# A change to a kernel

A Trainium2 kernel in raw Bass. Each change is traced through the code before it is run; then its result is given, and at the end why.

## The inputs

From the reference program:

~~~python
kernel_name = 'mk_adaln_ffn_d2_seqx_r4_f7fab0'
~~~

The reference program's inputs, by name, type and shape:

~~~text
x: float32 [8, 256, 256]
itok_B_0_2: int32 [8]
itok_B_0_8: int32 [8]
L0_cond_Wi0: float32 [5, 256, 1024]
L0_cond_Wi1: float32 [5, 256, 1024]
L0_cond_Wo: float32 [5, 1024, 256]
L0_cond_sWi0: float32 [256, 1024]
L0_cond_sWi1: float32 [256, 1024]
L0_cond_sWo: float32 [1024, 256]
L0_cond_g0: float32 [512, 256]
L0_cond_g1: float32 [256, 2]
L0_ffn_ln_gamma: float32 [256]
L0_ffn_ln_beta: float32 [256]
L0_ffn_router_w: float32 [8, 256]
L0_ffn_gate_up_w: float32 [8, 1024, 256]
L0_ffn_down_w: float32 [8, 256, 512]
L1_cond_W1: float32 [10, 256, 64]
L1_cond_b1: float32 [10, 64]
L1_cond_W2: float32 [10, 64, 256]
L1_cond_b2: float32 [10, 256]
L1_cond_gamma: float32 [10, 256]
L1_cond_beta: float32 [10, 256]
L1_ffn_w1: float32 [1024, 256]
L1_ffn_b1: float32 [1024]
L1_ffn_w2: float32 [256, 1024]
L1_ffn_b2: float32 [256]
~~~

## The kernel

This version passes the check below. Parts that the changes do not touch are left out, as marked.

~~~python
from contextlib import ExitStack
import numpy as np
import concourse.bass as bass
from concourse import mybir
P = 128
F32, F16, BF16, I32 = mybir.dt.float32, mybir.dt.float16, mybir.dt.bfloat16, mybir.dt.int32
ALU = mybir.AluOpType
ACT = mybir.ActivationFunctionType
AX = mybir.AxisListType.X
SX, SW = 16.0, 1024.0
SH = 256.0
SN, SE, SHE = 8.0, 256.0, 64.0
MAGIC = 1.5 * 2.0 ** 23
def hold(eng, reg, sem, value, met):
    if isinstance(value, int):
        eng.wait_ge(sem, value)
# ... lines 17 to 19 left out
    eng.wait_ge(sem, reg)
def linker(eng, sem, base=0):
    n = [0]
    def link(ins, reg=None, met=None):
        n[0] += 1
        ins.then_inc(sem, 1)
        if reg is None:
            eng.wait_ge(sem, base + n[0])
        else:
            hold(eng, reg, sem, base + n[0], met)
    link.n = n
    return link
def build(nc, x, xT, itokA, itokC, Wi0, Wi1, Wo, sWi0, sWi1, sWo, g0, g1T, gamma0, beta0, routerT, guT, dnT,
          cW1, cb1T, cW2, cb2, cgamma, cbeta, w1T, b1T, w2T, b2, out, stop=None):
    NB, S, D = x.shape
    TOK = NB * S
    NT = TOK // P
    TB = S // P
    KD = D // P
    NEA, _, F = Wi0.shape
    FC = F // P
    PAIRS = FC // 2
    NP = 2 * PAIRS
    E, _, F2 = guT.shape
    FE = F2 // 2
    KE = FE // P
    NL, _, A = cW1.shape
# ... lines 47 to 49 left out
    assert (D, F, S, FE, NBLK % UNR) == (256, 1024, 256, 512, 0)
# ... lines 51 to 53 left out
    with ExitStack() as ctx:
# ... lines 55 to 58 left out
        def sem(name):
            return ctx.enter_context(nc.semaphore(name))
        xb_sb = sb("xb_sb", [P, TB, D])
        xt_area = sb("xt_area", [P, 2 * KD * TOK], F16)
        moe_area = sb("moe_area", [P, 2 * (KD * E * F2 + KE * E * D)], F16)
        ffn_area = sb("ffn_area", [P, 4 * (KD * F * 2 + FC * D) // 1], F16)
        stage = sb("stage", [P, 2, KD * F])
        gelu_g = sb("gelu_g", [P, 2, S])
        hid = sb("hid", [P, 2, S])
        hid_hl = sb("hid_hl", [P, 2, 2, 2, S], F16)
        S_out = sb("S_out", [P, TB, D])
        E_out = sb("E_out", [P, TB, D])
        XN = sb("XN", [P, TB, D])
        xnT = sb("xnT", [P, KD, S])
# ... lines 73 to 75 left out
        rw_sb = sb("rw_sb", [P, KD, E])
        LG = sb("LG", [P, NT, E])
# ... lines 78 to 82 left out
        rev_e = sb("rev_e", [P, E])
# ... lines 84 to 97 left out
        ng, nd = KD * E * F2, KE * E * D
        GUh = moe_area[:, 0:ng].rearrange("p (k e f) -> p k e f", k=KD, e=E)
        GUl = moe_area[:, ng:2 * ng].rearrange("p (k e f) -> p k e f", k=KD, e=E)
        DNh = moe_area[:, 2 * ng:2 * ng + nd].rearrange("p (k e d) -> p k e d", k=KE, e=E)
        DNl = moe_area[:, 2 * ng + nd:].rearrange("p (k e d) -> p k e d", k=KE, e=E)
# ... lines 103 to 106 left out
        early = moe_area[:, ng:].bitcast(F32)
        xT_in = early[:, 0:KD * TOK].rearrange("p (u k n) -> p u k n", u=4, k=KD)
        sW_in = early[:, KD * TOK:KD * TOK + 3 * nw].rearrange("p (j v) -> p j v", j=3)
        halves = [pb(f"psum_half{i}", [P, 4, 512]) for i in range(2)]
        pG = [halves[0][:, i, :] for i in range(2)]
        pL = [halves[0][:, 2 + i, :] for i in range(2)]
        pD = halves[1][:, 0:2, :]
        pM, pR = halves[1][:, 2, :], halves[1][:, 3, :]
        x_in = [sem(f"x_in{u}") for u in range(4)]
        w_in = [sem(f"w_in{u}") for u in range(6)]
# ... lines 117 to 123 stand in the diff
        gt_done, hg_done, wb_done, xnt_done, log_done = (sem(n) for n in (
            "gt_done", "hg_done", "wb_done", "xnt_done", "log_done"))
        gTc_done, dlt_done, w_done, y_done, bn_done, nrm_done, xnTc_done, lg_done = (sem(n) for n in (
            "gTc_done", "dlt_done", "w_done", "y_done", "bn_done", "nrm_done", "xnTc_done", "lg_done"))
# ... lines 128 to 144 stand in the diff
                hi, lo = (ffn_w(1, 4 + q)[:, h * half:(h + 1) * half, :] for q in range(2))
                return src, hi, lo, SW, 0, 3 * i + 2
            if u < 8:
                h = u - 6
                src = stage[:, 1, :].rearrange("p (k f) -> p k f", k=KD)[:, :, h * 512:h * 512 + 512]
                hi, lo = (w[:, :, bass.ds(i, 1), h * 512:h * 512 + 512] for w in (GUh, GUl))
                return src, hi, lo, SE, 1, 2 * i + 2
            src = stage[:, 0, 0:KE * D].rearrange("p (k d) -> p k d", k=KE)
# ... lines 153 to 160 stand in the diff
            j, h = u // 2, u % 2
            if j < 2:
                src = sW_in[:, j, :].rearrange("p (k f) -> p k f", k=KD)[:, :, h * 512:h * 512 + 512]
                hi, lo = (ffn_w(0, 2 * j + q)[:, :, h * 512:h * 512 + 512] for q in range(2))
            else:
                src = sW_in[:, j, :].rearrange("p (c d) -> p c d", c=FC)[:, h * 4:h * 4 + 4, :]
                hi, lo = (ffn_w(0, 4 + q)[:, h * 4:h * 4 + 4, :] for q in range(2))
            return src, hi, lo, SW, w_in[u]
        def flat3(ap):
            return ap.rearrange("p k e f -> p k (e f)") if len(ap.shape) == 4 else ap
        with nc.Block() as blk:
            @blk.sync
            def _(sp):
# ... lines 174 to 182 stand in the diff
                                         xT_v[u, :, k]).then_inc(x_in[u], 16)
                    else:
                        j, h = u // 2, u % 2
                        if j < 2:
                            w = (sWi0, sWi1)[j].rearrange("(k p) f -> p k f", p=P)[:, :, h * 512:h * 512 + 512]
# ... lines 188 to 191 left out
                        sp.dma_start(dst, w).then_inc(w_in[u], 16)
                sp.dma_start(g0_sb[:, :, :], g0.rearrange("(c p) d -> p c d", p=P)).then_inc(gate_in, 16)
                sp.dma_start(g1_row, g1T.rearrange("(a j) d -> a j d", a=1)).then_inc(gate_in, 16)
                sp.dma_start(rw_sb[:, :, :], routerT.rearrange("(k p) e -> p k e", p=P)).then_inc(gate_in, 16)
# ... lines 196 to 221 stand in the diff
                    if not first:
                        sp.wait_ge(res_stored, g * 16)
                        sp.wait_ge(xn_stored, g * 16)
                    sp.dma_start(xb_sb[:, :, :], x.rearrange("b (t p) d -> p b t d", p=P)[:, bass.ds(g, 1)]
                                 ).then_inc(xb_in, 16)
                def store_xn(g):
                    sp.wait_ge(res_done, g + 1)
                    sp.dma_start(res_dram.rearrange("(b t p) d -> p b t d", t=TB, p=P)[:, bass.ds(g, 1)],
                                 xb_sb[:, :, :]).then_inc(res_stored, 16)
# ... lines 231 to 242 stand in the diff
            @blk.gpsimd
            def _(pool):
                link = linker(pool, consts)
                link(nc.gpsimd.memset(ident[:, :], 0.0))
# ... lines 247 to 258 left out
                link(nc.gpsimd.iota(rev_e[:, :], pattern=[[-1, E]], base=E, channel_multiplier=0,
                                    allow_small_or_imprecise_dtypes=True))
                assert link.n[0] == 10
                pool.wait_ge(small_in, 32)
                def gate(g):
                    lk = linker(pool, pool_link, g * POOL_LINKS)
                    pool.wait_ge(dlt_done, g + 1)
                    nc.gpsimd.tensor_tensor(ex2, ebase, dl2, ALU.pow).then_inc(ex_done, 1)
                    pool.wait_ge(y_done, g + 1)
                    pool.wait_ge(xb_in, g * 16 + 16)
                    xb = xb_sb[:, :, :]
                    nc.gpsimd.tensor_tensor(xb, xb, XN[:, :, :], ALU.add).then_inc(res_done, 1)
                    pool.wait_ge(bn_done, g + 1)
                    lk(nc.gpsimd.tensor_tensor(vpe, mv[:, :, 1], eps2, ALU.add))
                    nc.gpsimd.tensor_tensor(rstd, vpe, mhalf, ALU.pow).then_inc(rstd_done, 1)
                    pool.wait_ge(nrm_done, g + 1)
                    gb = gam[:, :].unsqueeze(1).to_broadcast([P, TB, D])
                    bb = bet[:, :].unsqueeze(1).to_broadcast([P, TB, D])
                    lk(nc.gpsimd.tensor_tensor(XN[:, :, :], XN[:, :, :], gb, ALU.mult))
                    nc.gpsimd.tensor_tensor(XN[:, :, :], XN[:, :, :], bb, ALU.add).then_inc(xn_ready, 1)
                    assert lk.n[0] == POOL_LINKS
                gate(0)
                with pool.Fori(1, NB) as g:
# ... lines 282 to 325 stand in the diff
                    dve.wait_ge(dn_done, count)
                    nc.vector.tensor_scalar(dst[:, :, :], pD[:, :, 0:D], 1.0 / (SH * SW), None,
                                            ALU.mult).then_inc(ev_done, 1)
                def gate(slot, g, lk):
                    if slot == 1:
                        dve.wait_ge(gt_done, g + 1)
                        nc.vector.tensor_copy(gT, pR[:, 0:4]).then_inc(gTc_done, 1)
                    if slot == 2:
                        dve.wait_ge(hg_done, g + 1)
                        for j in range(2):
                            lk(nc.vector.scalar_tensor_tensor(junk_row, pR[0:1, 0:D], 0.0, g1_row[:, j, :],
                                                              ALU.max, ALU.mult, accum_out=logit2[:, j:j + 1]))
                        lk(nc.vector.tensor_reduce(mx1, logit2, AX, ALU.max))
                        nc.vector.tensor_scalar(dl2, logit2, mx1, None, ALU.subtract).then_inc(dlt_done, 1)
                    if slot == 3:
                        dve.wait_ge(ex_done, g + 1)
                        lk(nc.vector.tensor_reduce(sm1, ex2, AX, ALU.add))
                        lk(nc.vector.reciprocal(rs1, sm1))
                        nc.vector.tensor_scalar(w2row, ex2, rs1, None, ALU.mult).then_inc(w_done, 1)
                    if slot == 4:
                        dve.wait_ge(wb_done, g + 1)
                        lk(nc.vector.tensor_copy(wbc, pR[:, 0:2]))
                        lk(nc.vector.tensor_scalar(S_out[:, :, :], S_out[:, :, :], wbc[:, 1:2], None, ALU.mult))
                        dve.wait_ge(xb_in, g * 16 + 16)
                        nc.vector.scalar_tensor_tensor(XN[:, :, :], E_out[:, :, :], wbc[:, 0:1], S_out[:, :, :],
                                                       ALU.mult, ALU.add).then_inc(y_done, 1)
                    if slot == 5:
                        dve.wait_ge(y_done, g + 1)
                        lk(nc.vector.bn_stats(bst[:, 0, :], XN[:, 0, :]))
                        lk(nc.vector.bn_stats(bst[:, 1, :], XN[:, 1, :]), held, (consts, 10))
                        lk(nc.vector.bn_aggr(mv[:, 0, :], bst[:, 0, :]), held, (consts, 10))
                        nc.vector.bn_aggr(mv[:, 1, :], bst[:, 1, :]).then_inc(bn_done, 1)
                    if slot == 6:
                        dve.wait_ge(rstd_done, g + 1)
                        dve.wait_ge(res_done, g + 1)
                        dve.wait_ge(bn_done, g + 1)
                        for t in range(TB):
                            r = nc.vector.tensor_scalar(XN[:, t, :], XN[:, t, :], mv[:, t, 0:1], rstd[:, t:t + 1],
                                                        ALU.subtract, ALU.mult)
# ... lines 365 to 418 stand in the diff
            def _(pe):
# ... lines 420 to 429 stand in the diff
                        for bank, j in ((pG[q], 0), (pL[q], 2)):
                            o = bank[:, c * S:(c + 1) * S]
                            wh, wl = ffn_w(s, j), ffn_w(s, j + 1)
                            for k in range(KD):
                                nc.tensor.matmul(o, wh[:, k, f], XTh[:, k, tok], start=(k == 0), stop=False)
                                nc.tensor.matmul(o, wh[:, k, f], XTl[:, k, tok], start=False, stop=False)
                                last = nc.tensor.matmul(o, wl[:, k, f], XTh[:, k, tok], start=False,
                                                        stop=(k == KD - 1))
                    last.then_inc(up_done, 1)
                def down(i, p):
                    q, s = p % 2, p // PAIRS
                    n = i * NP + p
                    pe.wait_ge(hl_done, n + 1)
                    if p == 0 and not (isinstance(i, int) and i == 0):
# ... lines 444 to 450 stand in the diff
                        for c in range(2):
                            f = 2 * (p % PAIRS) + c
                            hh, hl = hid_hl[:, q, 0, c, ts], hid_hl[:, q, 1, c, ts]
                            nc.tensor.matmul(pD[:, t, 0:D], hh, woh[:, f, :],
                                             start=(p % PAIRS == 0 and c == 0), stop=False)
                            nc.tensor.matmul(pD[:, t, 0:D], hh, wol[:, f, :], start=False, stop=False)
                            last = nc.tensor.matmul(pD[:, t, 0:D], hl, woh[:, f, :], start=False,
                                                    stop=(p % PAIRS == PAIRS - 1 and c == 1))
                    last.then_inc(dn_done, 1)
                def gate(step, g):
                    if step == "columns":
                        pe.wait_ge(ev_done, g * 2 + 2)
                        for c in range(2 * KD):
                            src = (E_out if c < KD else S_out)[0:1, 0, (c % KD) * P:(c % KD + 1) * P]
                            last = nc.tensor.matmul(pR[:, c:c + 1], src, ones[0:1, 0:1], start=True, stop=True)
                        last.then_inc(gt_done, 1)
                    if step == "hidden":
                        pe.wait_ge(gTc_done, g + 1)
                        for c in range(2 * KD):
                            last = nc.tensor.matmul(pR[0:1, 0:D], gT[:, c:c + 1], g0_sb[:, c, :],
                                                    start=(c == 0), stop=(c == 2 * KD - 1))
                        last.then_inc(hg_done, 1)
                    if step == "weights":
                        pe.wait_ge(w_done, g + 1)
                        nc.tensor.matmul(pR[:, 0:2], ones[0:1, :], w2row, start=True, stop=True).then_inc(wb_done, 1)
                    if step == "transpose":
# ... lines 477 to 514 stand in the diff
        onehot_slot = xt_area[:, :].bitcast(F32).rearrange("p (a m) -> p a m", a=NA)
        blk_vals = ffn_area[:, 12 * nw // 2:12 * nw // 2 + 2 * NA * 3 * NBLK].bitcast(F32).rearrange(
            "p (a v j) -> p a v j", a=NA, v=3)
        work = stage[:, :, :].rearrange("p a b -> p (a b)")
        NTE = NT * E
# ... lines 520 to 522 left out
        def te(ap):
            return ap.rearrange("p (t e) -> p t e", e=E)
# ... lines 525 to 533 left out
        nb_f, nb_raw, start_f = sn[:, 0:E], sn[:, E:2 * E], sn[:, 2 * E:3 * E]
        bend = [sn[:, 3 * E:4 * E], sn[:, 4 * E:5 * E]]
        nb_i = tile_of(13, I32)[:, 0:E]
# ... lines 537 to 542 left out
        be_cmp = work[0:1, 19 * NTE:19 * NTE + NBLK * E].rearrange("p (j e) -> p j e", e=E)
# ... lines 544 to 551 left out
        shift_done, exp_done, mask_done, prefix_done, slots_done, vals_done, table_done, dest_ready = (
            sem(n) for n in ("shift_done", "exp_done", "mask_done", "prefix_done", "slots_done",
                             "vals_done", "table_done", "dest_ready"))
        route_link = sem("route_link")
        def over_e(ap):
            return ap.unsqueeze(2).to_broadcast([P, NT, E])
        def over_t(ap):
            return ap.unsqueeze(1).to_broadcast([P, NT, E])
        with nc.Block() as blk:
# ... lines 561 to 571 left out
            def _(dve):
# ... lines 573 to 575 left out
                v.tensor_tensor(d_t, LG[:, :, :], over_e(m16), ALU.subtract).then_inc(shift_done, 1)
# ... lines 577 to 580 left out
                lk(v.tensor_tensor(p_t, ex_t, over_e(r16), ALU.mult))
# ... lines 582 to 628 left out
                v.tensor_tensor(blk_vals[:, :, 1, :], blk_vals[:, :, 2, :],
                                sm[:, 64:64 + NA].unsqueeze(2).to_broadcast(shape), ALU.mult).then_inc(vals_done, 1)
# ... lines 631 to 671 left out
        xg_in, moe_stored = [sem(f"xg_in{u}") for u in range(UNR)], [sem(f"moe_stored{u}") for u in range(UNR)]
        xt_done, xh_done, xl_done, gu_done, silu_done, hm_done, ht_done, hth_done, htl_done, dnb_done, out_ready = (
            sem(n) for n in ("xt_done", "xh_done", "xl_done", "gu_done", "silu_done", "hm_done", "ht_done",
                             "hth_done", "htl_done", "dnb_done", "out_ready"))
        mix_link = sem("mix_link")
# ... lines 677 to 698 left out
        adapt_in, ffn1_in = sem("adapt_in"), sem("ffn1_in")
        with nc.Block() as blk:
            @blk.gpsimd
            def _(pool):
                held = pool.alloc_register("held_pool")
                def gather(i, u, links, wait=True):
# ... lines 705 to 707 left out
                    nc.gpsimd.tensor_copy(tok_col[:, u:u + 1], tok_i[:, bass.ds(j, 1)]).then_inc(mix_link, 1)
# ... lines 709 to 711 left out
                def scatter(i, u, links):
# ... lines 713 to 715 left out
                    nc.gpsimd.tensor_copy(dest_col[:, u:u + 1], dest_i[:, bass.ds(j, 1)]).then_inc(mix_link, 1)
# ... lines 717 to 734 left out
            def _(act):
                def split_x(j):
                    act.wait_ge(xt_done, j + 1)
                    nc.scalar.activation(xgT[:, 0], pX[:, 0:D].rearrange("p (k s) -> p k s", k=KD), ACT.Copy,
                                         scale=SN).then_inc(xh_done, 1)
                def block(j, last=False):
                    act.wait_ge(gu_done, j + 1)
                    nc.scalar.activation(sg, pG[0][:, :], ACT.Silu,
                                         scale=gate_silu[:, bass.ds(j, 1)]).then_inc(silu_done, 1)
# ... lines 744 to 746 left out
                    nc.scalar.activation(hT[:, 0], pH[:, :].rearrange("p (k s) -> p k s", k=KE),
                                         ACT.Copy).then_inc(hth_done, 1)
# ... lines 749 to 773 left out
            def _(dve):
                def split_x(j):
                    dve.wait_ge(xh_done, j + 1)
                    nc.vector.scalar_tensor_tensor(xgT[:, 1], pX[:, 0:D].rearrange("p (k s) -> p k s", k=KD), SN,
                                                   xgT[:, 0], ALU.mult, ALU.subtract).then_inc(xl_done, 1)
                def emit(i, u):
# ... lines 780 to 782 left out
                    nc.vector.tensor_scalar(orow[u], pD[:, 0, 0:D], 1.0 / (SHE * SE), None,
                                            ALU.mult).then_inc(out_ready, 1)
                def block(i, u, first=False, last=False):
                    j = i * UNR + u
                    dve.wait_ge(silu_done, j + 1)
                    nc.vector.scalar_tensor_tensor(hm, pL[0][:, :], gate_up_s[:, bass.ds(j, 1)], sg,
                                                   ALU.mult, ALU.mult).then_inc(hm_done, 1)
# ... lines 790 to 794 left out
                    nc.vector.tensor_tensor(hT[:, 1], pH[:, :].rearrange("p (k s) -> p k s", k=KE), hT[:, 0],
                                            ALU.subtract).then_inc(htl_done, 1)
# ... lines 797 to 806 left out
            def _(pe):
# ... lines 808 to 836 left out
                def down(j):
                    e = pe.value_load(be_i[0:1, bass.ds(j, 1)], min_val=0, max_val=E - 1)
                    pe.wait_ge(htl_done, j + 1)
                    if not (isinstance(j, int) and j == 0):
                        pe.wait_ge(out_ready, j)
                    for k in range(KE):
                        wh = DNh[:, k, bass.ds(e, 1), :].rearrange("p e d -> p (e d)")
                        wl = DNl[:, k, bass.ds(e, 1), :].rearrange("p e d -> p (e d)")
                        o = pD[:, 0, 0:D]
                        nc.tensor.matmul(o, hT[:, 0, k, :], wh, start=(k == 0), stop=False)
                        nc.tensor.matmul(o, hT[:, 1, k, :], wh, start=False, stop=False)
                        last = nc.tensor.matmul(o, hT[:, 0, k, :], wl, start=False, stop=(k == KE - 1))
                    last.then_inc(dnb_done, 1)
# ... lines 850 to 893 left out
        rows_in = [sem(f"rows_in{q}") for q in range(2)]
        rows_used, t2_done, t2c_done, m1_done, relu_done, m2_done, pre_done, pre_link = (sem(n) for n in (
            "rows_used", "t2_done", "t2c_done", "m1_done", "relu_done", "m2_done", "pre_done", "pre_link"))
        var_done, rstd2_done, nrm2_done, x3_done, t3_done, t3c_done, max_done, c_link, cp_link = (sem(n) for n in (
            "var_done", "rstd2_done", "nrm2_done", "x3_done", "t3_done", "t3c_done", "max_done", "c_link", "cp_link"))
        wq_link, wt_ready, wt_done, wd_ready, wd_done, wq_done = (sem(n) for n in (
            "wq_link", "wt_ready", "wt_done", "wd_ready", "wd_done", "wq_done"))
        one_row = sem("one_row")
        pT2, pA, pT3, pW = pR, pM, pG[0], pG[1]
        def scale_chain(lk, v, dve, part, top, diag, full, step, inv, bank, n, t_ready, t_done, d_ready, d_done, base):
# ... lines 904 to 906 left out
            v.tensor_scalar(diag, ident[0:n, 0:n], top, None, ALU.mult).then_inc(d_ready, 1)
# ... lines 908 to 916 left out
        with nc.Block() as blk:
            @blk.sync
            def _(sp):
                rank_rows = moe_dram[0:TOPK * TOK, :].rearrange("(r b t p) d -> p b r t d", r=TOPK, t=TB, p=P)
                res_rows = res_dram.rearrange("(b t p) d -> p b t d", t=TB, p=P)
                for b in range(NB):
# ... lines 923 to 925 left out
                    sp.dma_start(X[:, b * TB:(b + 1) * TB, :], res_rows[:, b]).then_inc(rows_in[q], 16)
# ... lines 927 to 929 left out
            def _(pool):
# ... lines 931 to 942 left out
                for b in range(NB):
                    x3 = X3[:, b * TB:(b + 1) * TB, :]
# ... lines 945 to 949 left out
            def _(act):
                for b in range(NB):
# ... lines 952 to 954 left out
                    nc.scalar.activation(x2T, pT2.rearrange("p (k s) -> p k s", k=KD), ACT.Copy).then_inc(t2c_done, 1)
# ... lines 956 to 958 left out
                    nc.scalar.activation(aH[0:A, :], pA[0:A, 0:S], ACT.Relu, bias=aB1[:, b:b + 1]).then_inc(relu_done, 1)
                for b in range(NB):
                    act.wait_ge(t3_done, b + 1)
                    nc.scalar.activation(x3T[:, :, b * S:(b + 1) * S], pT3.rearrange("p (k s) -> p k s", k=KD),
                                         ACT.Copy).then_inc(t3c_done, 1)
# ... lines 964 to 1044 left out
        d_link, xt_rdy, xt_dn, xd_rdy, xd_dn = (sem(n) for n in ("d_link", "xt_rdy", "xt_dn", "xd_rdy", "xd_dn"))
        s1_done, r1_done, q1_done, mm1_done, g_done, gmax_done = (sem(n) for n in (
            "s1_done", "r1_done", "q1_done", "mm1_done", "g_done", "gmax_done"))
        ht_rdy, ht_dn, hd_rdy, hd_dn, s2_done, b2_done, z_done, rh_done, qh_act, qh_dve, acc_done, o_done, out_stored = (
            sem(n) for n in ("ht_rdy", "ht_dn", "hd_rdy", "hd_dn", "s2_done", "b2_done", "z_done", "rh_done",
# ... lines 1050 to 1053 left out
        with nc.Block() as blk:
            @blk.sync
            def _(sp):
                o_rows = out.rearrange("b (t p) d -> p b t d", p=P)
                for b in range(NB):
                    sp.wait_ge(o_done, b + 1)
                    sp.dma_start(o_rows[:, b], X3[:, b * TB:(b + 1) * TB, :]).then_inc(out_stored, 16)
                sp.wait_ge(out_stored, 16 * NB)
            @blk.gpsimd
            def _(pool):
                pool.wait_ge(b2_done, 1)
                for b in range(NB):
                    xb = X[:, b * TB:(b + 1) * TB, :]
                    nc.gpsimd.tensor_tensor(xb, xb, b2s.unsqueeze(1).to_broadcast([P, TB, D]), ALU.add).then_inc(z_done, 1)
            @blk.scalar
            def _(act):
# ... lines 1070 to 1074 left out
                for f in range(FC):
                    act.wait_ge(mm1_done, f + 1)
                    nc.scalar.activation(h_all[:, f, :], halves[f % 2][:, :, :].rearrange("p b n -> p (b n)"), ACT.Gelu,
                                         bias=b1s[:, f:f + 1], scale=s1).then_inc(g_done, 1)
                for n, f in enumerate(act_chunks):
                    act.wait_ge(rh_done, f + 1)
                    nc.scalar.activation(hq[:, f, :], h_all[:, f, :], ACT.Copy, bias=-MAGIC).then_inc(qh_act, 1)
            @blk.vector
            def _(dve):
# ... lines 1084 to 1087 left out
                for c in range(NCH):
                    xc = x3T[:, :, c * CH:(c + 1) * CH]
                    v.tensor_scalar(xc, xc, xinv, MAGIC, ALU.mult, ALU.add).then_inc(r1_done, 1)
                lk(v.tensor_tensor(s1, xstep, wstep[:, 0:1], ALU.mult))
                v.tensor_scalar(b1s, b1_sb, s1, None, ALU.mult).then_inc(s1_done, 1)
# ... lines 1093 to 1097 left out
                def to_grid(f):
                    v.tensor_scalar(h_all[:, f, :], h_all[:, f, :], hinv, MAGIC, ALU.mult, ALU.add).then_inc(rh_done, 1)
                to_grid(0)
                lk(v.tensor_tensor(s2, hstep, wstep[:, 1:2], ALU.mult))
                v.tensor_scalar(b2s, b2_sb, s2, None, ALU.mult).then_inc(b2_done, 1)
                for f in range(FC):
                    if f + 1 < FC:
                        to_grid(f + 1)
                    if f not in act_chunks:
                        dve.wait_ge(rh_done, f + 1)
                        v.tensor_scalar(hq[:, f, :], h_all[:, f, :], MAGIC, None, ALU.subtract).then_inc(qh_dve, 1)
                for b in range(NB):
# ... lines 1110 to 1112 left out
                    v.scalar_tensor_tensor(X3[:, b * TB:(b + 1) * TB, :], bank, s2, X[:, b * TB:(b + 1) * TB, :],
                                           ALU.mult, ALU.add).then_inc(o_done, 1)
# ... lines 1115 to 1169 left out
~~~

## The check

Each version is built for the chip and then run in the instruction-level simulator with its race detector on. The run must end, and the outputs must be finite and agree with the reference within bounds. A version can fail by a data race, a semaphore race, a deadlock, NaN or inf, wrong values, a read of memory that it has not written, or a refusal by the build. The simulator fills memory that was never written with NaN and refuses most reads of bytes that still belong to an earlier tile. The race detector takes semaphore waits and drains, with what follows from them, as order. Queue order serves between TensorE's matmuls and transposes, except in the row-tile case below; on another engine it does not order a compute instruction's write after an earlier compute instruction's read, whatever the distance. It also counts as data races, when nothing orders them, two engines on one PSUM bank and 32-partition quadrant, reads included; two matmuls from different row tiles of one tiling mode into one bank and quadrant; and two Pool instructions in which different Q7 cores both read or both write the same 16 partitions, the cores being counted from each operand's start partition. A wait on an engine's compute instruction covers its earlier compute instructions. Most reads of SBUF or PSUM bytes last written under another tensor's name are refused, padding included.

## Change 1, to the kernel above

~~~diff
--- before.py
+++ after.py
@@ -117,7 +117,7 @@
         small_in, ids_in = sem("small_in"), sem("ids_in")
         xb_in, gate_in, res_stored = sem("xb_in"), sem("gate_in"), sem("res_stored")
         buf_in = [sem("buf0_in"), sem("buf1_in")]
-        conv_hi, conv_lo = sem("conv_hi"), sem("conv_lo")
+        conv_hi, conv_lo, early_hi, early_lo = (sem(n) for n in ("conv_hi", "conv_lo", "early_hi", "early_lo"))
         up_done, dn_done = sem("up_done"), sem("dn_done")
         gelu_done, h_done, hh_done, hl_done = sem("gelu_done"), sem("h_done"), sem("hh_done"), sem("hl_done")
         ev_done = sem("ev_done")
@@ -128,17 +128,20 @@
         ex_done, res_done, rstd_done, xn_ready, xn_stored = (sem(n) for n in (
             "ex_done", "res_done", "rstd_done", "xn_ready", "xn_stored"))
         consts, dve_link, pool_link = sem("consts"), sem("dve_link"), sem("pool_link")
+        LAG = 2
         NCONV = 9
-        PRO = 10
-        SLOT_OF = [0, 0, 1, 2, 3, 4, 5, 6, 7]
+        PIECES = [[0, 1], [2], [3], [4], [5], [6], [7], [8]]
+        EARLY = ["x0", "w0", "w2", "w1", "w3", "w4", "w5", "x1", "x2", "x3"]
+        PRO = 3
+        EARLY_OF = [[3, 4], [5], [6], [7], [8], [9], [], []]
         DVE_LINKS, POOL_LINKS = 8 + 2, 2
         def conv_piece(u, i):
             half = FC // 2
             if u < 4:
-                j, h = u // 2, u % 2
+                j, h = 1 - u // 2, u % 2
                 src = stage[:, j, :].rearrange("p (k f) -> p k f", k=KD)[:, :, h * 512:h * 512 + 512]
                 hi, lo = (ffn_w(1, 2 * j + q)[:, :, h * 512:h * 512 + 512] for q in range(2))
-                return src, hi, lo, SW, j, (3 + 3 * i - 2 if j == 0 else 1 + 2 * i)
+                return src, hi, lo, SW, j, (3 * i + 1 if j == 0 else 2 * i + 1)
             if u < 6:
                 h = u - 4
                 src = stage[:, 0, :].rearrange("p (c d) -> p c d", c=FC)[:, h * half:(h + 1) * half, :]
@@ -153,8 +156,7 @@
             hi, lo = (w[:, :, bass.ds(i, 1), :] for w in (DNh, DNl))
             return src, hi, lo, SE, 0, 3 * i + 3
         def early_piece(n):
-            order = ["x0", "w0", "w2", "w4", "w1", "w3", "w5", "x1", "x2", "x3"]
-            kind, u = order[n][0], int(order[n][1])
+            kind, u = EARLY[n][0], int(EARLY[n][1])
             if kind == "x":
                 tok = slice(u * 512, u * 512 + 512)
                 return xT_in[:, u], XTh[:, :, tok], XTl[:, :, tok], SX, x_in[u]
@@ -174,9 +176,8 @@
                 sp.dma_start(itA[0:1, :], itokA.rearrange("(a n) -> a n", a=1)).then_inc(ids_in, 16)
                 sp.dma_start(itC[0:1, :], itokC.rearrange("(a n) -> a n", a=1)).then_inc(ids_in, 16)
                 xT_v = xT.rearrange("(u v) (k p) s -> u p k v s", u=4, p=P)
-                for n in range(PRO):
-                    kind, u = ["x0", "w0", "w2", "w4", "w1", "w3", "w5", "x1", "x2", "x3"][n]
-                    u = int(u)
+                for n in range(len(EARLY)):
+                    kind, u = EARLY[n][0], int(EARLY[n][1])
                     if kind == "x":
                         for k in range(KD):
                             sp.dma_start(xT_in[:, u, k].rearrange("p (v s) -> p v s", v=2),
@@ -196,26 +197,26 @@
                 sp.dma_start(gam[:, :], gamma0.partition_broadcast(P)).then_inc(small_in, 16)
                 sp.dma_start(bet[:, :], beta0.partition_broadcast(P)).then_inc(small_in, 16)
                 sp.wait_ge(ids_in, 32)
-                def loads(i):
+                def w_of(w, e):
+                    return w[bass.ds(e, 1), :, :]
+                def in_k(buf):
+                    return stage[:, buf, :].rearrange("p (k f) -> p k f", k=KD)
+                def loads_in(i):
                     e = sp.value_load(itA[0:1, bass.ds(i, 1)], min_val=0, max_val=NEA - 1)
-                    def w_of(w):
-                        return w[bass.ds(e, 1), :, :]
-                    first = isinstance(i, int)
-                    if not first:
-                        sp.wait_ge(conv_lo, i * NCONV + PRO - 1)
-                    sp.dma_start(stage[:, 1, :].rearrange("p (k f) -> p k f", k=KD),
-                                 w_of(Wi1).rearrange("e (k p) f -> p (e k) f", p=P)).then_inc(buf_in[1], 16)
-                    if not first:
-                        sp.wait_ge(conv_lo, i * NCONV + PRO)
-                    sp.dma_start(stage[:, 0, :].rearrange("p (k f) -> p k f", k=KD),
-                                 w_of(Wi0).rearrange("e (k p) f -> p (e k) f", p=P)).then_inc(buf_in[0], 16)
-                    sp.wait_ge(conv_lo, i * NCONV + PRO + 2)
+                    if not (isinstance(i, int) and i == 0):
+                        sp.wait_ge(conv_lo, i * NCONV - 1)
+                    sp.dma_start(in_k(1), w_of(Wi1, e).rearrange("e (k p) f -> p (e k) f", p=P)).then_inc(buf_in[1], 16)
+                    if not (isinstance(i, int) and i == 0):
+                        sp.wait_ge(conv_lo, i * NCONV)
+                    sp.dma_start(in_k(0), w_of(Wi0, e).rearrange("e (k p) f -> p (e k) f", p=P)).then_inc(buf_in[0], 16)
+                    sp.wait_ge(conv_lo, i * NCONV + 2)
+                    sp.dma_start(in_k(1), guT[bass.ds(i, 1), :, :].rearrange("e (k p) f -> p (e k) f", p=P)
+                                 ).then_inc(buf_in[1], 16)
+                    sp.wait_ge(conv_lo, i * NCONV + 4)
                     sp.dma_start(stage[:, 0, :].rearrange("p (c d) -> p c d", c=FC),
-                                 w_of(Wo).rearrange("e (c p) d -> p (e c) d", p=P)).then_inc(buf_in[0], 16)
-                    sp.wait_ge(conv_lo, i * NCONV + PRO + 4)
-                    sp.dma_start(stage[:, 1, :].rearrange("p (k f) -> p k f", k=KD),
-                                 guT[bass.ds(i, 1), :, :].rearrange("e (k p) f -> p (e k) f", p=P)).then_inc(buf_in[1], 16)
-                    sp.wait_ge(conv_lo, i * NCONV + PRO + 6)
+                                 w_of(Wo, e).rearrange("e (c p) d -> p (e c) d", p=P)).then_inc(buf_in[0], 16)
+                def load_down(i):
+                    sp.wait_ge(conv_lo, i * NCONV + 6)
                     sp.dma_start(stage[:, 0, 0:KE * D].rearrange("p (k d) -> p k d", k=KE),
                                  dnT[bass.ds(i, 1), :, :].rearrange("e (k p) d -> p (e k) d", p=P)).then_inc(buf_in[0], 16)
                 def load_residual(g, first=False):
@@ -231,12 +232,18 @@
                     sp.wait_ge(xn_ready, g + 1)
                     sp.dma_start(xn_dram.rearrange("(b t p) d -> p b t d", t=TB, p=P)[:, bass.ds(g, 1)],
                                  XN[:, :, :]).then_inc(xn_stored, 16)
-                loads(0)
+                loads_in(0)
                 load_residual(0, first=True)
-                with sp.Fori(1, NB) as i:
-                    loads(i)
-                    store_xn(i - 1)
-                    load_residual(i)
+                load_down(0)
+                loads_in(1)
+                load_down(1)
+                with sp.Fori(2, NB) as i:
+                    loads_in(i)
+                    store_xn(i - 2)
+                    load_residual(i - 1)
+                    load_down(i)
+                store_xn(NB - 2)
+                load_residual(NB - 1)
                 store_xn(NB - 1)
                 sp.wait_ge(xn_stored, 16 * NB)
                 sp.wait_ge(res_stored, 16 * NB)
@@ -282,44 +289,50 @@
                     gate(g)
             @blk.scalar
             def _(act):
-                for n in range(PRO):
+                def early(n):
                     src, hi, lo, scale, arrived = early_piece(n)
                     act.wait_ge(arrived, 32 if arrived in x_in else 16)
-                    nc.scalar.activation(hi, src, ACT.Copy, scale=scale).then_inc(conv_hi, 1)
+                    nc.scalar.activation(hi, src, ACT.Copy, scale=scale).then_inc(early_hi, 1)
                 def iteration(i):
+                    first = isinstance(i, int) and i == 0
                     for p in range(NP):
                         n = i * NP + p
                         q = p % 2
                         act.wait_ge(up_done, n + 1)
-                        if not (isinstance(i, int) and p == 0):
+                        if not (first and p == 0):
                             act.wait_ge(h_done, n)
                         nc.scalar.activation(gelu_g[:, :, :], pG[q][:, :].rearrange("p (c s) -> p c s", c=2),
                                              ACT.Gelu_apprx_tanh, scale=1.0 / (SX * SW)).then_inc(gelu_done, 1)
-                        for u in range(NCONV):
-                            if SLOT_OF[u] != p:
-                                continue
+                        for m in EARLY_OF[p] if first else []:
+                            early(m)
+                        for u in PIECES[p]:
                             src, hi, lo, scale, b, loads = conv_piece(u, i)
                             act.wait_ge(buf_in[b], loads * 16)
-                            if u == 0:
+                            if u == 0 and not first:
                                 act.wait_ge(up_done, i * NP)
+                            if u == 4 and not first:
                                 act.wait_ge(dn_done, i * NP)
-                            if u == 6 and isinstance(i, int):
-                                act.wait_ge(conv_lo, PRO)
-                            nc.scalar.activation(hi, src if u < 6 or True else src, ACT.Copy, scale=scale).then_inc(conv_hi, 1)
+                            if u == 6 and first:
+                                act.wait_ge(early_lo, len(EARLY))
+                            nc.scalar.activation(hi, src, ACT.Copy, scale=scale).then_inc(conv_hi, 1)
                         act.wait_ge(h_done, n + 1)
-                        if not (isinstance(i, int) and p < 2):
+                        if not (first and p < 2):
                             act.wait_ge(dn_done, n - 1)
                         nc.scalar.activation(hid_hl[:, q, 0], hid[:, :, :], ACT.Copy).then_inc(hh_done, 1)
+                for n in range(PRO):
+                    early(n)
                 iteration(0)
                 with act.Fori(1, NB) as i:
                     iteration(i)
             @blk.vector
             def _(dve):
                 held = dve.alloc_register("held_dve")
+                def early(n):
+                    src, hi, lo, scale, arrived = early_piece(n)
+                    dve.wait_ge(early_hi, n + 1)
+                    nc.vector.scalar_tensor_tensor(lo, src, scale, hi, ALU.mult, ALU.subtract).then_inc(early_lo, 1)
                 for n in range(PRO):
-                    src, hi, lo, scale, arrived = early_piece(n)
-                    dve.wait_ge(conv_hi, n + 1)
-                    nc.vector.scalar_tensor_tensor(lo, src, scale, hi, ALU.mult, ALU.subtract).then_inc(conv_lo, 1)
+                    early(n)
                 dve.wait_ge(gate_in, 48)
                 dve.wait_ge(consts, 10)
                 def evac(dst, count):
@@ -365,54 +378,56 @@
                         r.then_inc(nrm_done, 1)
                     if slot == 7:
                         dve.wait_ge(xnt_done, g + 1)
-                        nc.vector.tensor_copy(xnT[:, :, :], pR[:, :].rearrange("p (k s) -> p k s", k=KD)).then_inc(xnTc_done, 1)
+                        nc.vector.tensor_copy(xnT[:, :, :], pM[:, :].rearrange("p (k s) -> p k s", k=KD)).then_inc(xnTc_done, 1)
                     if slot == 8:
                         dve.wait_ge(log_done, g + 1)
                         nc.vector.tensor_scalar(LG[:, bass.ds(g * TB, TB), :],
-                                                pR[:, 0:TB * E].rearrange("p (t e) -> p t e", t=TB),
+                                                pM[:, 0:TB * E].rearrange("p (t e) -> p t e", t=TB),
                                                 1e4, -1e4, ALU.min, ALU.max).then_inc(lg_done, 1)
                 def iteration(i):
-                    first = isinstance(i, int)
+                    first = isinstance(i, int) and i == 0
+                    second = isinstance(i, int) and i == 1
                     lk = linker(dve, dve_link, (i - 1) * DVE_LINKS)
                     for p in range(NP):
                         n = i * NP + p
                         q = p % 2
-                        if p == 7 and not first:
-                            gate(7, i - 1, lk)
+                        if p == LAG and not first:
+                            evac(E_out, i * NP)
+                        if p == PAIRS + LAG:
+                            if not first:
+                                dve.wait_ge(y_done, i)
+                            evac(S_out, i * NP + PAIRS)
                         dve.wait_ge(gelu_done, n + 1)
                         if not (first and p == 0):
                             dve.wait_ge(hl_done, n)
                         nc.vector.scalar_tensor_tensor(hid[:, :, :], pL[q][:, :].rearrange("p (c s) -> p c s", c=2),
                                                        SH / (SX * SW), gelu_g[:, :, :],
                                                        ALU.mult, ALU.mult).then_inc(h_done, 1)
-                        for u in range(NCONV):
-                            if SLOT_OF[u] != p:
-                                continue
+                        for m in EARLY_OF[p] if first else []:
+                            early(m)
+                        for u in PIECES[p]:
                             src, hi, lo, scale, b, loads = conv_piece(u, i)
-                            dve.wait_ge(conv_hi, i * NCONV + PRO + u + 1)
+                            dve.wait_ge(conv_hi, i * NCONV + u + 1)
                             nc.vector.scalar_tensor_tensor(flat3(lo), src, scale, flat3(hi),
                                                            ALU.mult, ALU.subtract).then_inc(conv_lo, 1)
-                        if p == 4 and not first:
-                            gate(4, i - 1, lk)
                         dve.wait_ge(hh_done, n + 1)
                         nc.vector.tensor_tensor(hid_hl[:, q, 1], hid[:, :, :], hid_hl[:, q, 0],
                                                 ALU.subtract).then_inc(hl_done, 1)
-                        if p == 0 and not first:
-                            evac(E_out, i * NP)
-                        if p == 4:
-                            if not first:
-                                dve.wait_ge(y_done, i)
-                            evac(S_out, i * NP + PAIRS)
-                        if not first and p in (1, 2, 3, 5, 6):
-                            gate(p, i - 1, lk)
-                    if not first:
-                        gate(8, i - 1, lk)
-                        assert lk.n[0] == DVE_LINKS, lk.n
+                        if not first:
+                            if p in SLOTS_OF_LAST:
+                                gate(SLOTS_OF_LAST[p], i - 1, lk)
+                            if p in SLOTS_BEFORE and not second:
+                                gate(SLOTS_BEFORE[p], i - 2, lk)
+                SLOTS_OF_LAST = {2: 1, 3: 2, 4: 3, 5: 4, 6: 5, 7: 6}
+                SLOTS_BEFORE = {1: 7, 3: 8}
                 iteration(0)
-                with dve.Fori(1, NB) as i:
+                iteration(1)
+                with dve.Fori(2, NB) as i:
                     iteration(i)
                 evac(E_out, NB * NP)
                 lk = linker(dve, dve_link, (NB - 1) * DVE_LINKS)
+                gate(7, NB - 2, lk)
+                gate(8, NB - 2, lk)
                 for slot in range(1, 9):
                     gate(slot, NB - 1, lk)
             @blk.tensor
@@ -420,10 +435,10 @@
                 def up(i, p):
                     q, s = p % 2, p // PAIRS
                     n = i * NP + p
-                    if not (isinstance(i, int) and p < 2):
+                    if not (isinstance(i, int) and i == 0 and p < 2):
                         pe.wait_ge(h_done, n - 1)
                     if p == PAIRS:
-                        pe.wait_ge(conv_lo, i * NCONV + PRO + 4)
+                        pe.wait_ge(conv_lo, i * NCONV + 4)
                     tok = bass.ds(i * S, S)
                     for c in range(2):
                         f = slice((2 * (p % PAIRS) + c) * P, (2 * (p % PAIRS) + c + 1) * P)
@@ -444,7 +459,7 @@
                         pe.wait_ge(ev_done, i * 2)
                     if p == PAIRS:
                         pe.wait_ge(ev_done, i * 2 + 1)
-                        pe.wait_ge(conv_lo, i * NCONV + PRO + 6)
+                        pe.wait_ge(conv_lo, i * NCONV + 6)
                     woh, wol = ffn_w(s, 4), ffn_w(s, 5)
                     for t in range(TB):
                         ts = slice(t * P, (t + 1) * P)
@@ -477,38 +492,46 @@
                         pe.wait_ge(xn_ready, g + 1)
                         for t in range(TB):
                             for k in range(KD):
-                                last = nc.tensor.transpose(pR[:, k * S + t * P:k * S + (t + 1) * P],
+                                last = nc.tensor.transpose(pM[:, k * S + t * P:k * S + (t + 1) * P],
                                                            XN[:, t, k * P:(k + 1) * P], ident[:, :])
                         last.then_inc(xnt_done, 1)
                     if step == "logits":
                         pe.wait_ge(xnTc_done, g + 1)
                         for t in range(TB):
                             for k in range(KD):
-                                last = nc.tensor.matmul(pR[:, t * E:(t + 1) * E], xnT[:, k, t * P:(t + 1) * P],
+                                last = nc.tensor.matmul(pM[:, t * E:(t + 1) * E], xnT[:, k, t * P:(t + 1) * P],
                                                         rw_sb[:, k, :], start=(k == 0), stop=(k == KD - 1))
                         last.then_inc(log_done, 1)
-                pe.wait_ge(conv_lo, PRO)
+                def iteration(i):
+                    first = isinstance(i, int) and i == 0
+                    second = isinstance(i, int) and i == 1
+                    for p in range(NP):
+                        if first and p in (0, 2):
+                            pe.wait_ge(early_lo, PRO + len(EARLY_OF[0]) * (p // 2))
+                        up(i, p)
+                        if p >= LAG:
+                            if first and p - LAG in (0, 2):
+                                pe.wait_ge(early_lo, PRO + 3 + (p - LAG) // 2)
+                            down(i, p - LAG)
+                        elif not first:
+                            down(i - 1, NP - LAG + p)
+                        if not first:
+                            if p in GATE_OF_LAST:
+                                gate(GATE_OF_LAST[p], i - 1)
+                            if p in GATE_BEFORE and not second:
+                                gate(GATE_BEFORE[p], i - 2)
+                GATE_OF_LAST = {2: "columns", 3: "hidden", 5: "weights"}
+                GATE_BEFORE = {1: "transpose", 3: "logits"}
+                pe.wait_ge(consts, 10)
+                iteration(0)
                 pe.wait_ge(gate_in, 48)
-                pe.wait_ge(consts, 10)
-                STEP = {1: "columns", 2: "hidden", 4: "weights", 7: "transpose"}
-                for p in range(NP):
-                    up(0, p)
-                    if p:
-                        down(0, p - 1)
-                with pe.Fori(1, NB) as i:
-                    for p in range(NP):
-                        if p in (4, 7):
-                            gate(STEP[p], i - 1)
-                        up(i, p)
-                        if p in (1, 2):
-                            gate(STEP[p], i - 1)
-                        if p == 7:
-                            gate("logits", i - 1)
-                        if p:
-                            down(i, p - 1)
-                        else:
-                            down(i - 1, NP - 1)
-                down(NB - 1, NP - 1)
+                iteration(1)
+                with pe.Fori(2, NB) as i:
+                    iteration(i)
+                for p in range(LAG):
+                    down(NB - 1, NP - LAG + p)
+                gate("transpose", NB - 2)
+                gate("logits", NB - 2)
                 for step in ("columns", "hidden", "weights", "transpose", "logits"):
                     gate(step, NB - 1)
         NA = TOPK * NT
~~~

### Trace

1. The diff in order.
 - Semaphores `early_hi`, `early_lo` are added.
 - `PIECES`, `EARLY`, `EARLY_OF`, `PRO = 3`, `LAG = 2` replace `SLOT_OF` and `PRO = 10`.
 - `conv_piece` swaps Wi0/Wi1 order and load counts on `stage`.
 - Sync: `loads` is split into `loads_in` and `load_down`; batches 0 and 1 are peeled; `store_xn(i - 2)` and `load_residual(i - 1)` move.
 - Scalar/vector: early pieces interleave with pairs 0 to 4 of batch 0; evacuations move to p 2 and 6; gate slots 7 and 8 lag two batches.
 - Tensor: `down` lags two pairs; transposes and logits use `pM` instead of `pR`; the tail is extended.

2. Sizes. D=256, F=1024, S=256 and `xT` split as u=4, v=2 give NB=8, NP=8, PAIRS=4, KD=2, FC=8. `pM` is one 512-column fp32 bank in `halves[1]`. The furthest transpose column is 1*256+256=512, so it fits; `pD` holds banks 0,1 and `pR` bank 3.

3. Do the stage load counts agree? Buffer 1 gets Wi1 (load 2i+1) and then gu (2i+2); pieces 0,1 ask `2 * i + 1` and pieces 6,7 `2 * i + 2`. Buffer 0 gets Wi0, Wo, dn = 3i+1, 3i+2, 3i+3; pieces 2,3, then 4,5, then 8 ask exactly those.
 Reuse: gu waits `conv_lo` 9i+2 (pieces 0,1 finished), Wo 9i+4, dn 9i+6. Next batch's Wi1 waits 9i-1, which is piece 7 of i-1, and Wi0 waits 9i, piece 8. For i=1 these are 8 and 9; for i=7, 62 and 63. Each vector piece waited `conv_hi`, so scalar reads are covered too. No refill meets a reader.

4. Does batch 0 read unconverted shared weights? `up(0,0)` and `up(0,1)` use columns 0..511: x0, w0, w2, the first three entries; the wait is `early_lo` 3. `up(0,2)` and `up(0,3)` use 512..1023, w1 and w3: wait 3+2=5. `down(0,0)` needs w4: wait 6, entry index 5. `down(0,2)` needs w5: wait 7. These are produced by DVE at p=0,0,1,2, while PE asks for w1 and w3 before up(0,2), and for w4 and w5 after up(0,2) and up(0,4), which require DVE steps of earlier pairs. Tokens 512 and up (x1..x3) finish lo at p 2..4 of batch 0; `up(2,0)` waits `h_done` 15, and a wait on that covers those earlier vector instructions.

5. The early sources lie in `moe_area[:, ng:]`, under GUl and DNh. Can an expert conversion overwrite them? The first writer there is the lo of piece 6 at p=5. ACT waits `early_lo` 10 before hi of piece 6, and DVE then waits `conv_hi` 7. Pieces 7 and 8 come later on both engines. The first ten DMAs each have their full x or w semaphore awaited. This overlap is closed.

6. Expert weights in `ffn_w(1, ...)`. Piece 0 of batch i waits `up_done` 8i, so up reads of i-1 have ended. Piece 4 at p=3 waits `dn_done` 8i; the last of those downs is issued at PE p=1 of batch i, ahead of the requirement. `up(i,4)` waits `conv_lo` 9i+4, produced at p=2. `down(i,4)` waits 9i+6, produced at p=4, and is issued at PE p=6. No cycle appears.

7. Does the lag of two break `hid_hl`? Pair n writes slot n%2 after `dn_done` n-1, that is downs through n-2. PE issues down(n-2) after up(n), and ACT has already required up(n). Down(n-2) itself needs `hl_done` n-1. For n=2: down 0 needs hl 1, and ACT waits dn 1. `up(n)` waits `h_done` n-1, clearing both `pG[q]` and `pL[q]`. At n=63 the order is the same, and downs 62 and 63 stand in the tail.

8. pD and its evacuations. DVE order is S0 (ev 1), E0 (2), S1 (3), E1 (4). `down(0,4)` asks 1, `down(1,0)` asks 2, `down(1,4)` asks 3. S evacuation at p=6 waits `dn_done` 8i+4, with down(i,3) issued at PE p=5; E evacuation at p=2 waits 8i, issued at PE p=1. Both stand ahead of the h step, and the waiting downs come after up(i,6) or up(i,2), whose h waits are already satisfied. The final E evacuation waits 64, matched by the PE tail.

9. E_out and S_out overwrites. S at p=6 waits `y_done` i, produced by slot 4 at p=5 of the same iteration: in time. E at p=2 overwrites data read by slot 4 one iteration before; slot 5 waited on that `y_done`. PE's column reads are covered by `gt_done` in slot 1.

10. Gate pairing on PE and DVE. Columns at PE p=2 meets slot 1 at p=2; hidden 3 / slot 2 at 3; slot 3 at 4, weights 5 / slot 4 at 5; slots 5 and 6 follow. Transpose 1 / slot 7 at 1 and logits 3 / slot 8 at 3 serve batch i-2. At p=3 PE issues hidden then logits, and DVE waits in that order. Link count: 3+2+2+3=10 = `DVE_LINKS`; the printed slots 7 and 8 use no `lk`, so base (i-1)*10 stays right.

11. Is the single XN alive long enough? Batch i-2 is transposed at iteration i, p=1; slot 7 waits `xnt_done`. Slot 4 of batch i-1 rewrites XN at p=5. It also waits `xb_in` 16i, whose load waited `xn_stored` 16(i-1), so the store has read it. In the tail slots 7 and 8 of batch 6 come before slot 4 of batch 7.

12. pM reuse: logits overwrite after `xnTc_done`. The next transpose comes after up waits on a later `h_done`, covering slot 8's read. In the tail, transpose 7 waits `xn_ready` 8, which descends from nrm of batch 7, after slot 8 of batch 6. `pR` columns wait `ev_done` 2i, after the linked `wbc` copy. Different banks serve the two chains.

13. Could sync block the others? In iteration 2 it needs `conv_lo` 18, 20 and 22, then `xn_ready` 1, derived from slot 6 at iteration 1, p=7. Then it loads residual 1, needed only at iteration 2, p=5, and dn needed at p=7. Tail: store 6, load 7 (waits 112 on both stores), store 7. All eight residuals and XN rows are covered; LG gets batches 0..5 in the loops and 6,7 in the tail.

14. Remaining operands: PE waits `gate_in` before the first gate in iteration 1 and `consts` before all; ident, rw_sb and g0_sb are ready. Two semaphores are added, against the 256 on the core, of which some are reserved. The body of `hold` for register values is partly left out, but its integer path is printed.

15. The riskiest new access is the vector write of piece 6 into GUl over the early inputs, closed by `act.wait_ge(early_lo, len(EARLY))`. Next is XN held into the following iteration, closed by slot 7 before slot 4. No fault was found; the forecast is that it passes, with some doubt left for unprinted lines.

Verdict before the run: it passes the check (chance of passing: 87 in 100).

### Result

The version passed the check.

## Why change 1 passed

A near version failed with a data race:

~~~text
PsumBankConflict: PSUM bank conflict (core 0): PE WRITE(psum_half0) and the earlier Activation READ(psum_half0) both use PSUM bank 1, partitions 0-31, and nothing orders them: the earlier instruction is Activation instruction #33 and engine PE is only synchronized with Activation instructions through #32.
Prior Instruction I-355 : ACT Activation wait:S[h_done]>=7 out=[dt.float32@gelu_g_set:[[512, 128], [1, 512]]] in=[dt.float32@psum_half0_set+512:[[2048, 128], [1, 512]], 0, 0.00006103515625, 0] func=ActivationFunctionType.Gelu_apprx_tanh  update:S[gelu_done]++1
[cut]
~~~

From that version to this one (the hunks that bear on the fault; 5 others are left out):

~~~diff
--- before.py
+++ after.py
@@ -436,5 +436,5 @@
                     q, s = p % 2, p // PAIRS
                     n = i * NP + p
-                    if not (isinstance(i, int) and p < 2):
+                    if not (isinstance(i, int) and i == 0 and p < 2):
                         pe.wait_ge(h_done, n - 1)
                     if p == PAIRS:
~~~

The easiest place to break was the peeled `iteration(1)`. The old guard `not (isinstance(i, int) and p < 2)` was safe while only batch 0 had a Python integer `i`. With `i == 1` also an integer, it would drop the `h_done` wait for pairs 8 and 9. The new guard adds `i == 0`.

Pair 9, `up(1, 1)`, writes `pG[1]`, bank 1 of `psum_half0`, and now waits `h_done` 8. DVE raises that only after `gelu_done` 8, so the Gelu read of pair 7 and the `pL[1]` read have ended. Pair 8 waits `h_done` 7 for bank 0 in the same way.

The near version kept the old guard. Its message names an Activation Gelu waiting `h_done` >= 7, which is pair 7, reading `psum_half0_set+512`. PE, likely `up(1, 1)`, writes the same bank, synchronized only through #32 while the read is #33. The guard hunk restores exactly that wait.

The deciding rule is that two engines must be ordered on one PSUM bank and 32-partition quadrant. The check and message state it, and the Trainium skill's PSUM page describes such an overlap as a hardware error. The near version on a chip is not run.

The trace in hindsight. The forecast was right. Step 7 decided it with "`up(n)` waits `h_done` n-1", which holds for pairs 8 and 9. It never tested the guard for integer `i == 1`, and step 15 ranked other places as riskiest, so the true risk was closed only by a general statement. Step 12 leans on the same wait.

Step 1 is false in "pairs 0 to 4 of batch 0": `EARLY_OF` reaches p=5. Step 4 is false in "finish lo at p 2..4": x1, x2 and x3 are entries 7, 8 and 9, handled at p=3, 4 and 5. `h_done` 15 still covers them. Step 5 is false in "The first ten DMAs": the ten early pieces take fourteen DMAs, since each x piece issues one per `k`, and ACT awaits the full 32 or 16 for each piece. Step 14's doubt about the left-out part of `hold` is settled for the simulator only.

To carry over. When a loop trip is peeled into a Python call with a constant index, re-evaluate every `isinstance(i, int)` guard for the new index and check that each PSUM bank reuse in its first pairs keeps its wait.
